# A change to a kernel

A Trainium2 kernel in raw Bass. Each change is traced through the code before it is run; then its result is given, and at the end why.

## The inputs

From the reference program:

~~~python
kernel_name = 'mk_gnn_preln_d4_gnn_r32_650ca6'
~~~

The reference program's inputs, by name, type and shape:

~~~text
x: float32 [3125, 128]
src: int32 [100000]
dst: int32 [100000]
L0_gnn_W1: float32 [128, 256]
L0_gnn_b1: float32 [256]
L0_gnn_W2: float32 [256, 128]
L0_gnn_b2: float32 [128]
L0_gnn_eps: float32 []
L1_gnn_W1: float32 [128, 128]
L1_gnn_b1: float32 [128]
L1_gnn_W2: float32 [128, 128]
L1_gnn_b2: float32 [128]
L2_gnn_W1: float32 [4, 128, 128]
L2_gnn_b1: float32 [4, 128]
L2_gnn_W2: float32 [4, 128, 128]
L2_gnn_b2: float32 [4, 128]
L2_gnn_gamma: float32 [4, 128]
L2_gnn_beta: float32 [4, 128]
L3_gnn_l1_w: float32 [3, 128, 128]
L3_gnn_l1_b: float32 [3, 128]
L3_gnn_bn_gamma: float32 [384]
L3_gnn_bn_beta: float32 [384]
L3_gnn_l2_w: float32 [3, 384, 128]
L3_gnn_l2_b: float32 [3, 128]
L3_gnn_fp_w: float32 [384, 128]
L3_gnn_fp_b: float32 [128]
~~~

## The kernel

This version passes the check below. Parts that the changes do not touch are left out, as marked.

~~~python
from contextlib import ExitStack
import concourse.bass as bass
from concourse import mybir
F32 = mybir.dt.float32
BF16 = mybir.dt.bfloat16
F16 = mybir.dt.float16
I32 = mybir.dt.int32
ALU = mybir.AluOpType
ACT = mybir.ActivationFunctionType
AX = mybir.AxisListType
P = 128
CH = 128
GC = 2
# ... lines 14 to 18 left out
GW = 20
# ... lines 20 to 38 left out
def build(nc, a, out):
    N, D = a["x"].shape
    E = a["src"].shape[0]
    assert D == P
    PN = divisor(N, P)
# ... lines 44 to 46 left out
    BT = 5
    HT = (NT - 1) // 2
    G = -(-E // GE)
    G = -(-G // (2 * HG)) * 2 * HG
# ... lines 51 to 53 left out
    NCH = G * GC
# ... lines 55 to 58 left out
    KWS = [NTP + r * NT for r in RESTS]
# ... lines 60 to 64 left out
    PD = PN + 1
# ... lines 66 to 72 left out
    HC = HG * GC
    assert (2 * HC) % RING == 0 and HC >= RING + HG and HC % 2 == 0 and NCH % 2 == 0
    LAYERS = a["L2_gnn_W1"].shape[0]
    FW = P + 2
# ... lines 77 to 79 left out
    SPANS, j0 = [], 0
# ... lines 81 to 85 left out
    NC = len(SPANS)
    SPANS3, j0 = [], 0
# ... lines 88 to 94 left out
    with ctx:
# ... lines 96 to 101 left out
        RW = KR * GE
        OHW = -(-KWP // 64) * 64
        IOW = sum(KWS[:3]) + P
        SRW = max(RW, HC * P // 2)
        FTW = (STEPS + 1) * 16
        ADJ = sb("ADJ", [P, NT, AW], BF16)
        HPb = sb("HPb", [P, max(NT * 2 * FW + 2048, RING * OHW + 2 * HC * P + NT * GW, 8 * RW, 60 * P)], BF16)[:, :]
        XRf = sb("XRf", [P, max(NT * P, RW + SRW + sum(KWS[:2]) // 2 + 8 + P // 2 + GW * NT // 2 + FTW)], F32)[:, :]
        Zf = sb("Zf", [P, max(NT * P, 3 * NCH + (NCH + HC) // 2, 25 * P)], F32)[:, :]
        HP = HPb[:, 0:NT * 2 * FW].bitcast(F16).rearrange("p (t q f) -> p t q f", t=NT, q=2)
# ... lines 112 to 122 left out
        STW = sb("STW", [P, 4 * P], F32)
# ... lines 124 to 144 left out
        DI = small(NT)
        DEG = small(NT)
# ... lines 147 to 149 left out
        RS = small(NT)
        NBI = small(NT)
# ... lines 152 to 208 left out
        XRES = [XRf[:, j * P:(j + 1) * P] for j in range(NT)]
        XRES[0:6] = [Zf[:, j * P:(j + 1) * P] for j in range(6)]
        XRES[6], XRES[7], XRES[15] = (Zf[:, 3 * NCH + k * P:3 * NCH + (k + 1) * P] for k in range(3))
        MOVED = (0, 1, 2, 3, 4, 5, 6, 7, 15)
# ... lines 213 to 220 left out
        HB = Zf[:, 0:NT * P].bitcast(F16).rearrange("p (t q f) -> p t q f", t=NT, q=2)
# ... lines 222 to 228 left out
        di_d, s1_d = (dram(n, [N], F32) for n in ("di_d", "s1_d"))
# ... lines 230 to 234 left out
        s_in, s_w1, s_w, s_x, s_base, s_const, s_pad, s_rows = (sem("s_" + n) for n in
                                                          ("in", "w1", "w", "x", "base", "const", "pad", "rows"))
        s_dve0, s_dve1, s_act1, s_pool0 = (sem(n) for n in ("s_dve0", "s_dve1", "s_act1", "s_pool0"))
# ... lines 238 to 251 left out
        ev = {p: {n: sem(f"{p}_{n}") for n in ("agg red hi hp " + more).split()}
# ... lines 253 to 265 left out
        s_dout, s_dib, s_inv = sem("s_dout"), sem("s_dib"), sem("s_inv")
        s_dt, s_home = sem("s_dt"), sem("s_home")
# ... lines 268 to 281 left out
        def program(role, e):
# ... lines 283 to 298 left out
            if act:
# ... lines 300 to 309 left out
                e.dma_start(B_L0[:, :], a["L0_gnn_b1"].rearrange("(k p) -> p k", p=P),
                            allow_slow_non_contiguous=True).then_inc(s_w, 16)
                for q, n in enumerate(("b1", "b2", "gamma", "beta")):
                    e.dma_start(B_L2[:, q, :], a["L2_gnn_" + n].rearrange("l p -> p l"),
                                allow_slow_non_contiguous=True).then_inc(s_w, 16)
                for q, n in enumerate(("l1_b", "bn_gamma", "bn_beta", "l2_b")):
                    v = a["L3_gnn_" + n]
                    v = v.rearrange("q p -> p q") if len(v.shape) == 2 else v.rearrange("(q p) -> p q", p=P)
                    e.dma_start(B_L3[:, q, :], v, allow_slow_non_contiguous=True).then_inc(s_w, 16)
# ... lines 319 to 427 left out
            if sp:
                e.wait_ge(s_in, 16 * n_in)
                e.wait_ge(s_pad, 3)
                e.dma_start(base_d[0:G].rearrange("(k q) -> q k", k=KR),
                            dst_i[0:QG, :].rearrange("p (k e) -> p k e", k=KR)[:, :, 0],
                            allow_slow_non_contiguous=True).then_inc(s_base, 16)
                e.dma_start(base_d[G:G + 1].rearrange("(o n) -> o n", o=1), FL[0:1, 3:4]).then_inc(s_base, 16)
                e.wait_ge(s_base, 32)
                e.dma_start(ST[0:QG, 1, 0:KR].bitcast(I32), base_d[1:G + 1].rearrange("(k q) -> q k", k=KR),
                            allow_slow_non_contiguous=True).then_inc(s_base, 16)
# ... lines 438 to 440 left out
                e.dma_start(XS[0:PN], a["x"].rearrange("(t p) f -> p t f", p=PN)).then_inc(s_x, 16)
# ... lines 442 to 529 left out
        def first_norm(role, e, line, xs):
# ... lines 531 to 559 left out
            def low(tiles):
                for j in tiles:
                    e.wait_ge(E0["hi"], 2 * j + 3)
                    e.tensor_tensor(PIECES[j][0:PN, 1, :], ZSLOT[j % 6][0:PN], PIECES[j][0:PN, 0, :], ALU.subtract)\
                     .then_inc(E0["hp"], 1)
            def root():
                e.wait_ge(stats, 1)
                e.activation(SDV[0:PN], var, ACT.Sqrt, bias=EPSC[0:PN]).then_inc(sd, 1)
            def high(tiles):
                for j in tiles:
# ... lines 570 to 572 left out
                    if j >= 6:
                        e.wait_ge(E0["hp"], j - 4)
                    e.activation(PIECES[j][0:PN, 0, :], xs[0:PN, j, :], ACT.Relu, bias=NBI[0:PN, j:j + 1],
                                 scale=RS[0:PN, j:j + 1]).then_inc(E0["hi"], 1)
                    e.activation(ZSLOT[j % 6][0:PN], xs[0:PN, j, :], ACT.Relu, bias=NBI[0:PN, j:j + 1],
                                 scale=RS[0:PN, j:j + 1]).then_inc(E0["hi"], 1)
            return statistics, moments, scales, low, root, high
        def quick_build(role, e, after):
# ... lines 581 to 587 left out
            if role == "dve":
# ... lines 589 to 642 left out
                def part_a():
                    e.wait_ge(s_rowc, 6)
                    line(e.tensor_copy(PTH[:, 0:NCH], PT))
                    line(e.memset(PTH[:, NCH:NCH + HC], 0.0))
# ... lines 647 to 678 left out
            if role == "sp":
                def part_a():
# ... lines 681 to 688 left out
                    e.dma_start(col(flag_d), TMP[0:NT, 0:1], allow_slow_non_contiguous=True).then_inc(s_base, 16)
# ... lines 690 to 694 left out
            if role == "pe":
                def step(i, q):
# ... lines 697 to 710 left out
                def part_a():
                    with e.Fori(0, QS) as i:
                        step(i, 0)
                    with e.Fori(QS, PART_B) as i:
                        step(i, 1)
                def part_b():
                    with e.Fori(PART_B, 2 * QS) as i:
                        step(i, 1)
                    for q in range(2, KR):
                        with e.Fori(q * QS, (q + 1) * QS) as i:
                            step(i, q)
            if role == "act":
# ... lines 723 to 753 left out
                def part_b():
                    load_bases(PART_B - 1, 2)
                    e.wait_ge(s_x, 16)
# ... lines 757 to 765 left out
        def general_build(role, e):
# ... lines 767 to 774 left out
            if role == "dve":
# ... lines 776 to 780 left out
                e.wait_ge(s_x, 16)
# ... lines 782 to 788 left out
                def one_hots(w, c, k):
                    e.wait_ge(s_gox, w * NCH + c + 1)
# ... lines 791 to 794 left out
                for w in line.loop(GWN, 3):
                    line.sync()
                    e.wait_ge(s_goh, w * 2 * NCH + 2)
# ... lines 798 to 800 left out
                    with e.Fori(0, NCH // 2) as c:
                        for k in range(2):
                            one_hots(w, c * 2 + k, k)
                    e.wait_ge(s_gox, w * NCH + NCH + 2)
                    e.wait_ge(s_glo, w * 16 + 16)
                    acc = ACC[0:PD].rearrange("p (d t) -> p t d", t=NT)
                    hi = ADJ[0:PD, :, bass.ds(w * GW, GW)]
                    line(e.tensor_copy(hi, acc))
                    line.sync()
                    line(e.tensor_tensor(LOB[0:PD], acc, hi, ALU.subtract))
                line.sync()
            if role == "pe":
                def product(w, c, k, first, last):
                    e.wait_ge(s_goh, (w * NCH + c + 1) * 2 + 2)
                    e.matmul(ACC, OHG[k], OHK[k][:, 0:KV], start=first, stop=last,
                             skip_group_check=True).then_inc(s_gox, 1)
                with e.Fori(0, GWN) as w:
                    e.wait_ge(s_gline, w * 3 + 6)
                    product(w, 0, 0, True, False)
                    with e.Fori(0, NCH // 2 - 1) as c:
                        for k in range(2):
                            product(w, c * 2 + 1 + k, 1 - k, False, False)
                    product(w, NCH - 1, 1, False, True)
# ... lines 824 to 857 left out
        def layers(role, e, general, line):
            pe, act, dve, pool, sp = (role == r for r in ("pe", "act", "dve", "pool", "sp"))
            done = lambda s, n: e.wait_ge(s, n + 1)
            if pool:
                def home():
                    done(ev["L0"]["agg"], NC)
                    done(ev["L1a"]["hp"], NC)
                    for j in MOVED:
                        e.tensor_copy(XR[0:PN, j, :], XRES[j][0:PN]).then_inc(s_home, 1)
# ... lines 867 to 874 left out
            if dve:
# ... lines 876 to 881 left out
                n = SPANS[0][1]
# ... lines 883 to 888 left out
            def block(b):
                t = slice(b * BT, (b + 1) * BT) if isinstance(b, int) else bass.ds(b * BT, BT)
                return Zn[0:PN, t, :], HP[0:PN, t, 0, 0:P], HP[0:PN, t, 1, 0:P]
            ONE_SUM = ("L1a", "L2")
            def high_part(ph, b, z=None):
                zb, hi, lo = block(b)
                e.activation(hi, zb if z is None else z, ACT.Copy, scale=1.0 if ph in ONE_SUM else 1 / LOW)\
                 .then_inc(ev[ph]["hi"], 1)
            def low_part(ph, b, n, z=None):
                done(ev[ph]["hi"], n)
                zb, hi, lo = block(b)
                e.scalar_tensor_tensor(out=lo, in0=hi, scalar=-1.0 if ph in ONE_SUM else -LOW,
                                       in1=zb if z is None else z, op0=ALU.mult, op1=ALU.add)\
                 .then_inc(ev[ph]["hp"], 1)
            def tile_of(X, j):
                return X[0:PN, bass.ds(j, 1), :].rearrange("p o f -> p (o f)")
            def span(v, c):
                j0, n = SPANS[c]
                return v[:, j0 * PN:(j0 + n) * PN]
            def first_of(v, c, spans=SPANS):
                return v[:, 0:spans[c][1] * PN]
            def rows_of(v, c, spans=SPANS):
                n = spans[c][1]
                return v[0:PN, 0:n * P].rearrange("p (t f) -> p t f", f=P)
            def tiles_of(c, spans=SPANS):
                j0, n = spans[c]
                return range(j0, j0 + n)
            def sums(g, c, bank=0):
                return [first_of(PS[:, bank + 2 * (g % 2) + q, :], c) for q in range(2)]
            def each(v, c, spans=SPANS):
                j0, n = spans[c]
                return v[0:PN, j0:j0 + n].rearrange("p (t o) -> p t o", o=1).broadcast_to([PN, n, P])
            def sum_tiles(E_, H, c, accs, turned, group, before, spans=SPANS):
# ... lines 922 to 933 left out
                if general:
# ... lines 935 to 943 left out
                    e.sem_inc(E_["agg"], 1)
                else:
                    mm.then_inc(E_["agg"], 1)
            def turn_back(E_, c, off=0):
                done(E_["red"], c + 1)
                done(E_["x"], off + c)
                for m in range(SPANS[c][1]):
                    mm = e.transpose(PS[0:PN, 6, m * P:(m + 1) * P], GAT[:, m * PN:(m + 1) * PN], IDF[:, :])
                mm.then_inc(E_["tr"], 1)
            def di(j):
                return DI[0:PN, bass.ds(j, 1)]
            def z_of(j):
                return Zf[0:PN, bass.ds(j * P, P)]
            first_tile = {j0: c for c, (j0, n) in enumerate(SPANS)}
            E0 = ev["L0"]
            E1, E1b, E2 = ev["L1a"], ev["L1b"], ev["L2"]
            s_stat1, s_sd1, s_rs1 = s_ln[1]
# ... lines 961 to 966 stand in the diff
                    e.wait_ge(s_xg, 16)
                    statistics(range(NT))
                    moments()
                    scales()
                    low(range(NT))
                if act:
                    e.wait_ge(s_xg, 16)
                    root()
                    high(range(NT))
            if sp:
                if not general:
# ... lines 978 to 989 stand in the diff
                    e.dma_start(DT[0:NT, 0:nt * PN], deg_d[:, cols]).then_inc(s_dt, 16)
                    e.wait_ge(s_dt, k + 32)
                    if general:
                        done(E0["dg"], DG * c + 1)
# ... lines 994 to 1013 stand in the diff
                    line(e.tensor_scalar(z, z, 0.0, None, ALU.max))
                    line.sync()
                    e.tensor_reduce(MX[0:PN, ts], z, AX.X, ALU.max, negate=True).then_inc(E0["z"], 1)
                    if c == 0:
# ... lines 1018 to 1023 stand in the diff
                    line.sync()
                    for j in tiles_of(c):
# ... lines 1026 to 1032 stand in the diff
                    line(e.tensor_scalar(DIL[0:PN, ts], DI[0:PN, ts], LOW, None, ALU.mult))
                    line.sync()
                    line(e.tensor_tensor(RS[0:PN, ts], RS[0:PN, ts], DIL[0:PN, ts], ALU.mult))
                    line.sync()
                    line(e.scalar_tensor_tensor(out=NBI[0:PN, ts], in0=MV[0:PN, ts, 0], scalar=-1.0, in1=RS[0:PN, ts],
                                                op0=ALU.mult, op1=ALU.mult))
                    line.sync()
                    e.sem_inc(s_rs1, 1)
                    done(E0["ex"], j0 + nt)
                    for m, j in enumerate(tiles_of(c)):
                        line(e.tensor_scalar(z[:, m, :], XRES[j][0:PN], RS[0:PN, j:j + 1], NBI[0:PN, j:j + 1],
                                             ALU.mult, ALU.add))
                    line.sync()
# ... lines 1046 to 1057 stand in the diff
                    done(E0["zt"], n)
                    done(E0["d1"], 2 * c)
                    e.activation(first_of(GAT, c), first_of(ZT, c), ACT.Copy, scale=EPS0).then_inc(E0["ez"], 1)
                    for m in range(2):
                        done(E0["d1"], 2 * c + m + 1)
                        if m == 0:
# ... lines 1064 to 1069 stand in the diff
                                     accum_out=SE[0:PN, j:j + 1]).then_inc(E0["ex"], 1)
                        done(E0["ex"], j + 1)
                    e.wait_ge(s_stat1, n)
                    line(e.activation(SDV[0:PN, ts], MV[0:PN, ts, 1], ACT.Sqrt, bias=EPSC[0:PN]))
# ... lines 1074 to 1083 stand in the diff
                    done(E0["red"], c + 1)
                    done(E0["rg"], 2 * c + m)
                    e.matmul(first_of(HIDP, c), WB[:, m * P:(m + 1) * P], first_of(GAT, c), start=True, stop=True)\
                     .then_inc(E0["d1"], 1)
                def outputs0(c, m):
                    done(E0["rg"], 2 * c + m + 1)
                    if m == 0:
                        done(E0["z"], c)
                    for k in range(SPANS[c][1]):
                        mm = e.matmul(OUTP[0:PN, k * P:(k + 1) * P], HID[:, k * PN:(k + 1) * PN],
# ... lines 1094 to 1107 stand in the diff
                        for q in range(2):
                            mm = e.matmul(ZT[:, k * PN:(k + 1) * PN], PIECES[j][0:PN, q, :], IDB[0:PN, 0:PN],
# ... lines 1110 to 1118 stand in the diff
                        mm.then_inc(E0["dg"], 1)
                e.wait_ge(s_w, 16 * N_CONST)
                for c, (j0, nt) in enumerate(SPANS):
                    if c < 2:
                        e.wait_ge(s_adj, 1 + 2 * c)
                    if c >= 2:
                        done(E0["red"], c - 1)
                    acc = first_of(ACC0[c % 2], c)
                    for t in range(NT):
# ... lines 1128 to 1138 stand in the diff
                    if general:
                        for j in range(j0, j0 + nt):
                            for t in range(NT):
                                remainder_landed(0, j * NT + t + 1)
                                for q in range(2):
                                    mm = e.matmul(acc[:, (j - j0) * PN:(j - j0 + 1) * PN], PIECES[t][0:PN, q, :],
                                                  LOT[0:PN, 0:PN], start=False, stop=True, skip_group_check=True)
                                mm.then_inc(s_lom, 1)
                        e.wait_ge(s_lom, (j0 + nt) * NT + 1)
                        e.sem_inc(E0["agg"], 1)
                    else:
                        mm.then_inc(E0["agg"], 1)
# ... lines 1151 to 1161 stand in the diff
                e.wait_ge(s_inv, 1)
                line(e.tensor_copy(INVC, PS[:, 7, 0:1]))
                line.sync()
# ... lines 1165 to 1171 stand in the diff
                    done(E1["agg"], n)
                    done(E1["d1"], n - 1)
                    e.scalar_tensor_tensor(out=first_of(GAT, c), in0=sums(c, c)[0], scalar=1 / LOW,
                                           in1=first_of(DIB, c), op0=ALU.mult, op1=ALU.mult).then_inc(E1["red"], 1)
                    done(E1["d2"], n)
                    done(E1b["hi"], n - 1)
# ... lines 1178 to 1183 stand in the diff
                    for j in tiles_of(c):
                        xj = tile_of(XR, j)
# ... lines 1186 to 1192 stand in the diff
                    done(E1["d1"], n)
                    done(E1["d2"], n - 1)
# ... lines 1195 to 1200 stand in the diff
                def hidden(c):
                    done(E1["red"], c + 1)
                    e.matmul(first_of(PS[:, 4, :], c), WL1[:, 0], first_of(GAT, c), start=True, stop=True)\
                     .then_inc(E1["d1"], 1)
                def outputs(c):
                    done(E1["rg"], c + 1)
                    done(E1["z"], c)
                    for m in range(SPANS[c][1]):
                        mm = e.matmul(PS[0:PN, 5, m * P:(m + 1) * P], HID[:, m * PN:(m + 1) * PN], WL1[:, 1],
                                      start=True, stop=True)
                    mm.then_inc(E1["d2"], 1)
                e.wait_ge(s_sc[2], 1)
                e.matmul(PS[:, 7, 0:1], INV[0:1, :], ONEC[0:1, :], start=True, stop=True).then_inc(s_inv, 1)
                for c in range(NC):
                    def before(t):
# ... lines 1216 to 1222 stand in the diff
                            outputs(c - 1)
                    if c >= 2:
                        done(E1["red"], c - 1)
                    elif c == 0:
                        done(E0["red"], NC - 1)
                    acc = sums(c, c)[0]
                    sum_tiles(E1, HP, c, (acc, acc), False, 1, before)
            if dve:
                e.wait_ge(s_inv, 2)
                for c in range(NC):
                    n = c + 1
                    j0, nt = SPANS[c]
                    ts = slice(j0, j0 + nt)
# ... lines 1236 to 1240 left out
                    for m, j in enumerate(tiles_of(c)):
                        xj = tile_of(XR, j)
                        line(e.scalar_tensor_tensor(out=xj, in0=PS[0:PN, 6, m * P:(m + 1) * P], scalar=DI[0:PN, j:j + 1],
# ... lines 1244 to 1246 left out
                    for j in tiles_of(c):
                        line(stats_of(j))
                    line.sync()
                    for j in tiles_of(c):
# ... lines 1251 to 1254 left out
                    line(e.reciprocal(RS[0:PN, ts], SDV[0:PN, ts]))
                    line.sync()
                    line(e.tensor_scalar(RS[0:PN, ts], RS[0:PN, ts], LOW, None, ALU.mult))
                    line.sync()
                    line(e.scalar_tensor_tensor(out=NBI[0:PN, ts], in0=MV[0:PN, ts, 0], scalar=-1.0, in1=RS[0:PN, ts],
# ... lines 1260 to 1262 left out
                    z = rows_of(HIDN, c)
                    for m, j in enumerate(tiles_of(c)):
                        line(e.tensor_scalar(z[:, m, :], tile_of(XR, j), RS[0:PN, j:j + 1], NBI[0:PN, j:j + 1],
# ... lines 1266 to 1268 left out
                    e.scalar_tensor_tensor(out=HP[0:PN, ts, 1, 0:P], in0=z, scalar=0.0, in1=HP[0:PN, ts, 0, 0:P],
                                           op0=ALU.max, op1=ALU.subtract).then_inc(s_hp2, 1)
            if act:
                e.wait_ge(s_inv, 2)
                for c in range(NC):
                    n = c + 1
                    j0, nt = SPANS[c]
                    ts = slice(j0, j0 + nt)
                    done(E1b["agg"], n)
                    done(E1b["red"], n - 1)
                    e.activation(first_of(LOS, c), sums(NC + c, c)[1], ACT.Copy, scale=INVL).then_inc(E1b["lo"], 1)
                    e.wait_ge(s_stat, n)
                    e.activation(SDV[0:PN, ts], MV[0:PN, ts, 1], ACT.Sqrt, bias=EPSC[0:PN]).then_inc(s_sd, 1)
                    e.wait_ge(s_rs, n)
                    for j in tiles_of(c):
                        e.activation(HP[0:PN, j, 0, 0:P], tile_of(XR, j), ACT.Relu, bias=NBI[0:PN, j:j + 1],
                                     scale=RS[0:PN, j:j + 1]).then_inc(s_hi2, 1)
            if pe:
                for c in range(NC):
                    def before(t):
# ... lines 1289 to 1292 left out
                        if c == 0 and t in first_tile:
                            done(E1b["hp"], first_tile[t] + 1)
# ... lines 1295 to 1298 left out
                    else:
                        done(E1["red"], NC - 1 + c)
                    sum_tiles(E1b, HB, c, sums(NC + c, c), False, 2, before)
            if sp:
# ... lines 1303 to 1306 left out
                def rows_out(v, x):
                    e.dma_start(v.rearrange("(t p) -> p t", p=PN), x[0:PN], allow_slow_non_contiguous=True)\
                     .then_inc(s_dout, 16)
                def row_piece(v, r):
                    e.dma_start(ROWP[0:PN], bcast(v[r * PIECE:(r + 1) * PIECE], PN)).then_inc(s_dout, 16)
                done(E0["d2"], NC)
# ... lines 1313 to 1315 left out
                row_piece(di_d, 0)
# ... lines 1317 to 1319 left out
                for r in range(1, NB):
                    e.wait_ge(s_dout, 17 * (r + 1))
                    row_piece(di_d, r)
# ... lines 1323 to 1327 left out
                e.wait_ge(s_dout, 102)
                rows_out(s1_d, DEG)
            def bias2(q, l):
                return B_L2[:, q, bass.ds(l, 1)]
            def zc_of(j):
                return Zf[:, bass.ds(j * PN, PN)]
            def turned_block(b):
                return RB[b % 2][0:PN, 0:BT * P].rearrange("p (t f) -> p t f", f=P)
            if dve:
                absolute(e, line, SDV[:, 0:LAYERS], B_L2[:, Q_GA, :])
                absolute(e, line, RS[:, 0:LAYERS], B_L2[:, Q_BE, :])
                line.sync()
                line(e.scalar_tensor_tensor(out=SDV[:, 0:LAYERS], in0=SDV[:, 0:LAYERS], scalar=N ** 0.5,
                                            in1=RS[:, 0:LAYERS], op0=ALU.mult, op1=ALU.add))
# ... lines 1342 to 1344 left out
                line(e.reciprocal(RS[:, 0:LAYERS], SDV[:, 0:LAYERS]))
# ... lines 1346 to 1350 left out
            def row_sum(r, t):
                if t == 0:
                    e.wait_ge(s_dout, 33 + 17 * r)
                line(e.tensor_tensor_reduce(out=JUNK[0:PN], in0=ADJ[0:PN, t, r * PIECE:(r + 1) * PIECE],
                                            in1=ROWP[0:PN], scale=1.0, scalar=0.0, op0=ALU.mult,
                                            op1=ALU.add, accum_out=SUMS[0:PN, t, r:r + 1]))
                line.sync()
                if t == NT - 1:
                    if general:
                        rest_of_row_sums(3 + LAYERS, r)
                    if r < NB - 1:
                        e.sem_inc(s_dout, 1)
# ... lines 1363 to 1409 left out
            def rest_of_row_sums(group, r):
                for j in line.loop(BT, 3 * NT):
                    for t in line.loop(NT, 3):
                        line.sync()
                        remainder_landed(group, (r * BT + j) * NT + t + 1)
                        line(e.tensor_tensor(STW[0:PN, 0:PN], LOT[0:PN, 0:PN], ROWP[0:PN, bass.ds(j * PN, PN)], ALU.mult))
                        line.sync()
                        line(e.tensor_reduce(STW[0:PN, PN:PN + 1], STW[0:PN, 0:PN], AX.X, ALU.add))
                        line.sync()
                        to = SUMS[0:PN, bass.ds(t, 1), r]
                        line(e.tensor_tensor(to, to, STW[0:PN, PN:PN + 1], ALU.add))
                        line.sync()
                        e.sem_inc(s_lom, 1)
            def close_row_sums():
                line.sync()
                line(e.tensor_reduce(DEG[0:PN], SUMS[0:PN], AX.X, ALU.add))
                line.sync()
                line(e.tensor_tensor(DEG[0:PN], DEG[0:PN], DI[0:PN], ALU.mult))
                line.sync()
                e.sem_inc(s_dout, 1)
            def layer2(l, last):
                base = l * NC
                if dve:
                    if isinstance(l, int) and l == 0:
                        e.wait_ge(s_hp2, NC)
                    else:
                        done(E2["hp"], l * NB)
                    settle()
                    for c in range(NC):
                        n = base + c + 1
                        done(E2["d2"], n)
                        e.tensor_scalar(span(Zf, c), first_of(P2, c), bias2(Q_B2, l), None, ALU.add)\
                         .then_inc(E2["z"], 1)
                        done(E2["z"], n)
                        line(e.bn_stats(STATS[:, 0, c, :], span(Zf, c)))
# ... lines 1445 to 1460 left out
                    if not last:
                        up = RS[:, bass.ds(l, 1)]
# ... lines 1463 to 1472 left out
                if act:
                    for c in range(NC):
                        n = base + c + 1
                        done(E2["agg"], n)
                        done(E2["d1"], n - 1)
                        e.activation(first_of(STW, c), first_of(AG[c % 2], c), ACT.Copy, scale=CF)\
                         .then_inc(E2["red"], 1)
                        done(E2["d1"], n)
                        done(E2["d2"], n - 1)
                        settle()
                        e.activation(first_of(HID, c), first_of(P1, c), ACT.Relu, bias=bias2(Q_B1, l))\
                         .then_inc(E2["rg"], 1)
                    e.wait_ge(s_bn["var"], l + 1)
                    e.activation(BNS, BNM[:, 1:2], ACT.Sqrt, bias=EPSC).then_inc(s_bn["sd"], 1)
                    e.wait_ge(s_bn["ab"], l + 1)
                    def relu(b):
                        zb = Zf[:, b * BT * PN:(b + 1) * BT * PN]
                        e.activation(zb, zb, ACT.Relu, bias=BNB[:, 0:1], scale=BNA[:, 0:1]).then_inc(s_bn["rel"], 1)
# ... lines 1491 to 1504 left out
            def sum_span(l, c, before):
# ... lines 1506 to 1508 left out
                sum_tiles(E2, HP, c, (acc, acc), False, 3 + l, before)
# ... lines 1510 to 1516 left out
            def next_span(l):
                def before(t):
                    if t % BT == 0:
                        if t // BT + 1 < NB:
                            turn_block(l, t // BT + 1)
                        done(E2["hp"], l * NB + t // BT + 1)
                return before
            def rest_of_layer(l):
                def hidden(c):
                    done(E2["red"], l * NC + c + 1)
                    e.matmul(first_of(P1, c), WB[:, 0:P], first_of(STW, c), start=True, stop=True)\
                     .then_inc(E2["d1"], 1)
                def outputs(c):
                    done(E2["rg"], l * NC + c + 1)
                    done(E2["z"], l * NC + c)
                    e.matmul(first_of(P2, c), WB[:, P:2 * P], first_of(HID, c), start=True, stop=True)\
                     .then_inc(E2["d2"], 1)
# ... lines 1534 to 1550 left out
                e.wait_ge(E2["d2"], (l + 1) * NC + 1)
# ... lines 1552 to 1562 left out
            RSU, NBU = MX, SE
            RB3 = [PS[:, 0:2, :].rearrange("p b c -> p (b c)"), PS[:, 2:4, :].rearrange("p b c -> p (b c)")]
            MINE3 = BT - 1
            def third_norm():
                def low(b):
# ... lines 1568 to 1575 left out
                    ts = slice(b * BT, (b + 1) * BT)
                    e.scalar_tensor_tensor(out=HP[0:PN, ts, 1, 0:P], in0=zb, scalar=0.0, in1=HP[0:PN, ts, 0, 0:P],
                                           op0=ALU.max, op1=ALU.subtract).then_inc(E3["hp"], 1)
                for b in range(NB):
                    ts = slice(b * BT, (b + 1) * BT)
# ... lines 1581 to 1584 left out
                    e.sem_inc(E2["hp"], 1)
# ... lines 1586 to 1609 left out
            def third_high(b):
                ts = slice(b * BT, (b + 1) * BT)
                e.wait_ge(s_stat3, b + 1)
                e.activation(SDV[0:PN, ts], MV[0:PN, ts, 1], ACT.Sqrt, bias=EPSC[0:PN]).then_inc(s_sd3, 1)
# ... lines 1614 to 1618 left out
                for m in range(BT):
                    j = b * BT + m
                    e.activation(HP[0:PN, j, 0, 0:P], tile_of(XR, j), ACT.Relu, bias=NBI[0:PN, j:j + 1],
                                 scale=RS[0:PN, j:j + 1]).then_inc(E3["hi"], 1)
                if b:
                    done(E3["hp"], b)
                for m in range(MINE3):
                    j = b * BT + m
                    e.activation(GZ[0:PN, m * P:(m + 1) * P], tile_of(XR, j), ACT.Relu, bias=NBI[0:PN, j:j + 1],
                                 scale=RS[0:PN, j:j + 1]).then_inc(s_z3, 1)
# ... lines 1629 to 1696 left out
            VA, BR, CA = HPf[:, 9 * P:15 * P], HPf[:, 15 * P:18 * P], HPf[:, 21 * P:23 * P]
# ... lines 1698 to 1702 left out
            if sp:
                done(E2["d2"], NC * LAYERS)
                e.wait_ge(s_dout, 118)
# ... lines 1706 to 1757 left out
            if dve:
                for c in range(NC + 1):
# ... lines 1760 to 1791 left out
                    e.scalar_tensor_tensor(out=HB[0:PN, j0:j0 + nt, 1, :], in0=HB[0:PN, j0:j0 + nt, 0, :], scalar=-LOW,
                                           in1=z, op0=ALU.mult, op1=ALU.add).then_inc(E3b["hp"], 1)
# ... lines 1794 to 1800 left out
            if act:
                for c in range(NC + 1):
# ... lines 1803 to 1816 left out
                    for m, j in enumerate(tiles_of(k, SPANS3)):
                        e.activation(HID[0:PN, m * P:(m + 1) * P], tile_of(XR, j), ACT.Relu, bias=NBU[0:PN, j:j + 1],
                                     scale=RSU[0:PN, j:j + 1]).then_inc(E3["ht"], 1)
                    row()
                    done(E3["z"], n)
                    e.activation(HB[0:PN, j0:j0 + nt, 0, :], rows_of(HIDN, k, SPANS3), ACT.Copy, scale=1 / LOW)\
                     .then_inc(E3b["hi"], 1)
# ... lines 1824 to 1915 left out
                                done(E3b["hp"], first_tile3[t] + 1)
# ... lines 1917 to 1921 left out
            if act:
                def join(c):
                    done(E3b["agg"], c + 1)
                    done(E3b["y"], c)
                    e.activation(first_of(GAT, c), sums(c, c, 4)[1], ACT.Copy, scale=1 / LOW).then_inc(E3b["lo"], 1)
                join(0)
                join(1)
                for j in range(3):
                    e.wait_ge(s_vt, j + 1)
                    line(e.copy(L2T[:, j].rearrange("p g n -> p (g n)"), PS[:, prep[j], 0:3 * P]))
                    line(e.activation(BBR[:, j * P:(j + 1) * P], IDF[:, :], ACT.Identity,
                                      bias=B_L3[:, R_B2, j:j + 1], scale=0.0))
# ... lines 1934 to 1944 left out
                e.activation(SDV[:, 0:3], MV[:, 0:3, 1], ACT.Sqrt, bias=EPSC).then_inc(s_bn["sd"], 1)
                e.wait_ge(s_bn["ab"], LAYERS + 1)
            if dve:
# ... lines 1948 to 1979 left out
                def scaled():
# ... lines 1981 to 1984 left out
                    scale = CA[:, 0:P].rearrange("p (o n) -> p o n", o=1).broadcast_to([P, 2, P])
# ... lines 1986 to 2039 left out
            if act:
# ... lines 2041 to 2046 left out
                def high(j, k, n):
                    e.wait_ge(s_vd, n + 2)
                    e.activation(HB[0:PN, bass.ds(j, 1), 0, :].rearrange("p o f -> p (o f)"),
                                 S3[k % 2][0:PN, 2 * P:3 * P], ACT.Copy, scale=di(j)).then_inc(Ec["hi"], 1)
# ... lines 2051 to 2068 left out
            if dve:
# ... lines 2070 to 2075 left out
                def post(j, k, n):
# ... lines 2077 to 2086 left out
                    hi, lo = (HB[0:PN, bass.ds(j, 1), q, :].rearrange("p o f -> p (o f)") for q in range(2))
                    e.scalar_tensor_tensor(out=lo, in0=hi, scalar=-LOW, in1=ZS[0:PN], op0=ALU.mult, op1=ALU.add)\
                     .then_inc(Ec["hp"], 1)
# ... lines 2090 to 2096 left out
            if sp:
                all_stored()
                for c, (j0, nt) in enumerate(SPANS):
                    done(Ec["x"], c)
                    e.dma_start(rows_of(HID, c), q1_d[j0:j0 + nt].rearrange("t p f -> p t f")).then_inc(s_q1l, 16)
                for c, (j0, nt) in enumerate(SPANS):
                    done(Ed["x"], NC + c + 1)
                    e.dma_start(out[j0 * PN:(j0 + nt) * PN].rearrange("(t p) f -> p t f", p=PN),
                                rows_of(O3[c % 2], c)).then_inc((s_q1, s_q1b)[c % 2], 16)
                for k in range(2):
                    out_landed(k, (NC + 1 - k) // 2)
            if dve:
                for c in range(NC):
# ... lines 2110 to 2125 left out
                    e.scalar_tensor_tensor(out=HP[0:PN, j0:j0 + nt, 1, 0:P], in0=HP[0:PN, j0:j0 + nt, 0, 0:P],
                                           scalar=-LOW, in1=z, op0=ALU.mult, op1=ALU.add).then_inc(Ed["hp"], 1)
# ... lines 2128 to 2143 left out
            if act:
                e.wait_ge(s_inv, 4)
                all_stored()
                for c in range(NC):
# ... lines 2148 to 2151 left out
                    e.activation(first_of(LOS, c), sums(c, c)[1], ACT.Copy, scale=1 / LOW).then_inc(Ec["lo"], 1)
                    done(Ec["z"], n)
                    e.activation(HP[0:PN, j0:j0 + nt, 0, 0:P], rows_of(HIDN, c), ACT.Copy, scale=1 / LOW)\
                     .then_inc(Ed["hi"], 1)
                for c in range(NC):
# ... lines 2157 to 2159 left out
                    e.activation(first_of(LOS, c), sums(NC + c, c)[1], ACT.Copy, scale=INVL).then_inc(Ed["lo"], 1)
# ... lines 2161 to 2176 left out
                            done(Ed["hp"], first_tile[t] + 1)
# ... lines 2178 to 2222 left out
~~~

## The check

Each version is built for the chip and then run in the instruction-level simulator with its race detector on. The run must end, and the outputs must be finite and agree with the reference within bounds. A version can fail by a data race, a semaphore race, a deadlock, NaN or inf, wrong values, a read of memory that it has not written, or a refusal by the build. The simulator fills memory that was never written with NaN and refuses most reads of bytes that still belong to an earlier tile. The race detector takes semaphore waits and drains, with what follows from them, as order. Queue order serves between TensorE's matmuls and transposes, except in the row-tile case below; on another engine it does not order a compute instruction's write after an earlier compute instruction's read, whatever the distance. It also counts as data races, when nothing orders them, two engines on one PSUM bank and 32-partition quadrant, reads included; two matmuls from different row tiles of one tiling mode into one bank and quadrant; and two Pool instructions in which different Q7 cores both read or both write the same 16 partitions, the cores being counted from each operand's start partition. A wait on an engine's compute instruction covers its earlier compute instructions. Most reads of SBUF or PSUM bytes last written under another tensor's name are refused, padding included.

## Change 1, to the kernel above

~~~diff
--- before.py
+++ after.py
@@ -961,6 +961,8 @@
             ACC0 = [PS[:, 1, :], PS[:, 0, :]]
             ZT, HIDP, OUTP, DEGP = (PS[:, b, :] for b in (2, 3, 5, 6))
             DG = 2 if general else 1
+            def degree_landed(c, p):
+                return 16 * ((1 + DG) * c + max(0, c - 1) + 2 + p)
             if general:
                 statistics, moments, scales, low, root, high = first_norm(role, e, line, XIN)
                 if dve:
@@ -978,12 +980,14 @@
                     e.wait_ge(s_add, G + 2 * HG)
                     e.wait_ge(s_mv, G + 2)
                 xt = a["x"].rearrange("(t p) f -> p t f", p=PN)
-                for v, j0, n in ((Zf, 0, 6), (Zf[:, 3 * NCH:], 6, 2), (XRf[:, 8 * P:], 8, 7),
-                                 (Zf[:, 3 * NCH + 2 * P:], 15, 1), (XRf[:, 16 * P:], 16, 9)):
-                    e.dma_start(v[0:PN, 0:n * P].rearrange("p (t f) -> p t f", f=P), xt[:, j0:j0 + n, :]).then_inc(s_x, 16)
+                def di_out(c, s):
+                    j0, nt = SPANS[c]
+                    e.wait_ge(s_rs1, c + 1)
+                    e.dma_start(di_d[j0 * PN:(j0 + nt) * PN].rearrange("(t p) -> p t", p=PN), DI[0:PN, j0:j0 + nt],
+                                allow_slow_non_contiguous=True).then_inc(s, 16)
                 for c, (j0, nt) in enumerate(SPANS):
                     cols = slice(j0 * PN, (j0 + nt) * PN)
-                    k = 16 * (2 + (DG - 1)) * c
+                    k = degree_landed(c, 0) - 32
                     e.dma_start(deg_d[:, cols].rearrange("(o t) d -> o t d", o=1), ADJ[PN:PD, :, cols]).then_inc(s_dt, 16)
                     e.wait_ge(s_dt, k + 16)
                     done(E0["dg"], DG * c)
@@ -994,20 +998,27 @@
                         e.dma_start(DT[0:NT, 0:nt * PN],
                                     lo_d[PN:PD, :, cols].rearrange("o t d -> (o t) d")).then_inc(s_dt, 16)
                         e.wait_ge(s_dt, k + 48)
+                    if c == 0:
+                        for v, j, n in ((Zf, 0, 6), (Zf[:, 3 * NCH:], 6, 2), (XRf[:, 8 * P:], 8, 7),
+                                        (Zf[:, 3 * NCH + 2 * P:], 15, 1), (XRf[:, 16 * P:], 16, 9)):
+                            e.dma_start(v[0:PN, 0:n * P].rearrange("p (t f) -> p t f", f=P), xt[:, j:j + n, :])\
+                             .then_inc(s_x, 16)
+                    else:
+                        di_out(c - 1, s_dt)
+                        e.wait_ge(s_dt, k + 16 * (2 + DG))
             if dve:
                 e.wait_ge(s_w, 16 * N_CONST)
                 line(e.memset(CF, 1 / LOW))
-                for c, (j0, nt) in enumerate(SPANS):
-                    n = c + 1
-                    ts = slice(j0, j0 + nt)
-                    done(E0["agg"], n)
-                    done(E0["ez"], n)
+                def gathered(c):
+                    done(E0["agg"], c + 1)
+                    done(E0["ez"], c + 1)
                     e.tensor_tensor(first_of(GAT, c), first_of(ACC0[c % 2], c), first_of(GAT, c), ALU.add)\
                      .then_inc(E0["red"], 1)
-                    done(E0["dg"], DG * n)
-                    line(e.tensor_scalar(DEG[0:PN, ts], DEGP[0:PN, ts], 1.0, None, ALU.add))
-                    done(E0["d2"], n)
+                def answered(c):
+                    j0, nt = SPANS[c]
+                    ts = slice(j0, j0 + nt)
                     z = rows_of(STW, c)
+                    done(E0["d2"], c + 1)
                     line(e.tensor_tensor(z, rows_of(OUTP, c), BB[0:PN].rearrange("p (o f) -> p o f", o=1)
                                          .broadcast_to([PN, nt, P]), ALU.add))
                     line.sync()
@@ -1018,6 +1029,8 @@
                         e.wait_ge(s_x, 96)
                     for m, j in enumerate(tiles_of(c)):
                         line(e.tensor_tensor(XRES[j][0:PN], XRES[j][0:PN], z[:, m, :], ALU.add))
+                    done(E0["dg"], DG * (c + 1))
+                    line(e.tensor_scalar(DEG[0:PN, ts], DEGP[0:PN, ts], 1.0, None, ALU.add))
                     line.sync()
                     for j in tiles_of(c):
                         line(e.bn_stats(LNS[0:PN, j, :], XRES[j][0:PN]))
@@ -1026,7 +1039,11 @@
                         line(e.bn_aggr(MV[0:PN, j, :], LNS[0:PN, j, :]))
                     line.sync()
                     e.sem_inc(s_stat1, 1)
-                    e.wait_ge(s_sd1, n)
+                def normed(c):
+                    j0, nt = SPANS[c]
+                    ts = slice(j0, j0 + nt)
+                    z = rows_of(STW, c)
+                    e.wait_ge(s_sd1, c + 1)
                     line(e.reciprocal(RS[0:PN, ts], SDV[0:PN, ts]))
                     line(e.reciprocal(DI[0:PN, ts], TMP[0:PN, ts]))
                     line.sync()
@@ -1046,12 +1063,23 @@
                     done(E1["hi"], j0 + nt)
                     e.scalar_tensor_tensor(out=HP[0:PN, ts, 1, 0:P], in0=z, scalar=0.0, in1=HP[0:PN, ts, 0, 0:P],
                                            op0=ALU.max, op1=ALU.subtract).then_inc(E1["hp"], 1)
+                for c in range(NC):
+                    gathered(c)
+                    if c:
+                        normed(c - 1)
+                    answered(c)
+                normed(NC - 1)
                 e.sem_inc(s_dout, 1)
                 e.wait_ge(s_soft, 1)
                 line(e.tensor_tensor(TMP[0:PN], MX[0:PN], SE[0:PN], ALU.subtract))
                 line.sync()
             if act:
                 e.wait_ge(s_w, 16 * N_CONST)
+                def high_parts(c):
+                    e.wait_ge(s_rs1, c + 1)
+                    for j in tiles_of(c):
+                        e.activation(HP[0:PN, j, 0, 0:P], XRES[j][0:PN], ACT.Relu, bias=NBI[0:PN, j:j + 1],
+                                     scale=RS[0:PN, j:j + 1]).then_inc(E1["hi"], 1)
                 for c, (j0, nt) in enumerate(SPANS):
                     n = c + 1
                     ts = slice(j0, j0 + nt)
@@ -1064,6 +1092,8 @@
                             done(E0["d2"], c)
                         e.activation(first_of(HID, c), first_of(HIDP, c), ACT.Relu, bias=B_L0[:, m:m + 1], scale=1 / LOW)\
                          .then_inc(E0["rg"], 1)
+                    if c:
+                        high_parts(c - 1)
                     done(E0["z"], n)
                     for m, j in enumerate(tiles_of(c)):
                         e.activation(EXPD[0:PN], rows_of(STW, c)[:, m, :], ACT.Exp, bias=MX[0:PN, j:j + 1],
@@ -1074,10 +1104,7 @@
                     line(e.activation(TMP[0:PN, ts], DEG[0:PN, ts], ACT.Sqrt))
                     line.sync()
                     e.sem_inc(s_sd1, 1)
-                    e.wait_ge(s_rs1, n)
-                    for j in tiles_of(c):
-                        e.activation(HP[0:PN, j, 0, 0:P], XRES[j][0:PN], ACT.Relu, bias=NBI[0:PN, j:j + 1],
-                                     scale=RS[0:PN, j:j + 1]).then_inc(E1["hi"], 1)
+                high_parts(NC - 1)
                 e.activation(SE[0:PN], SE[0:PN], ACT.Ln).then_inc(s_soft, 1)
             if pe:
                 def hidden0(c, m):
@@ -1094,14 +1121,15 @@
                                       WB[:, (2 + m) * P:(3 + m) * P], start=(m + k == 0), stop=(m == 1), skip_group_check=True)
                     if m == 1:
                         mm.then_inc(E0["d2"], 1)
-                def dense0(c, t):
-                    if t == 4:
+                def dense0(c, step):
+                    if step == 1:
                         hidden0(c, 0)
-                    if t == 9:
+                    if step == 2:
                         outputs0(c, 0)
                         hidden0(c, 1)
-                    if t == 15:
+                    if step == 3:
                         outputs0(c, 1)
+                        degrees(c)
                 def turned_z(c):
                     done(E0["ez"], c)
                     for k, j in enumerate(tiles_of(c)):
@@ -1110,9 +1138,10 @@
                                           start=(q == 0), stop=(q == 1))
                     mm.then_inc(E0["zt"], 1)
                 def degrees(c):
-                    done(E0["z"], c)
+                    if c:
+                        e.wait_ge(s_stat1, c)
                     for p in range(DG):
-                        e.wait_ge(s_dt, 16 * ((1 + DG) * c + 2 + p))
+                        e.wait_ge(s_dt, degree_landed(c, p))
                         for k, j in enumerate(tiles_of(c)):
                             mm = e.matmul(DEGP[0:PN, j:j + 1], DT[0:NT, k * PN:(k + 1) * PN], ONEB[0:NT], start=(p + k == 0),
                                           stop=(p == DG - 1), skip_group_check=True)
@@ -1128,11 +1157,9 @@
                         if c == 0:
                             done(E0["hp"], t + 1)
                         else:
-                            dense0(c - 1, t)
+                            dense0(c - 1, {3: 1, 7: 2, 12: 3}.get(t))
                         if t == 20:
                             turned_z(c)
-                        if t == 22:
-                            degrees(c)
                         for q in range(2):
                             mm = e.matmul(acc, PIECES[t][0:PN, q, :], ADJ[0:PN, t, j0 * PN:(j0 + nt) * PN],
                                           start=(t + q == 0), stop=(t + q == NT), skip_group_check=general)
@@ -1151,11 +1178,14 @@
             s_stat, s_sd, s_hi2, s_rs, s_hp2 = s_ln[2]
             DIB, HIDN = LOS, STW
             if sp:
-                e.wait_ge(s_dout, 1)
-                e.dma_start(di_d.rearrange("(t p) -> p t", p=PN), DI[0:PN], allow_slow_non_contiguous=True)\
-                 .then_inc(s_dout, 16)
-                e.wait_ge(s_dout, 17)
                 for c, (j0, nt) in enumerate(SPANS):
+                    if c == 0:
+                        done(E0["agg"], NC)
+                        done(E0["dg"], DG * NC)
+                    if c == 1:
+                        e.wait_ge(s_dout, 1)
+                        di_out(NC - 1, s_dout)
+                        e.wait_ge(s_dout, 17)
                     done(E1["red"], c)
                     e.dma_start(first_of(DIB, c), bcast(di_d[j0 * PN:(j0 + nt) * PN])).then_inc(s_dib, 16)
             if dve:
@@ -1165,7 +1195,6 @@
                 line(e.tensor_scalar(INVL, INVC, 1 / LOW, None, ALU.mult))
                 line.sync()
                 e.sem_inc(s_inv, 1)
-                e.wait_ge(s_home, len(MOVED))
                 for c in range(NC):
                     n = c + 1
                     e.wait_ge(s_dib, 16 * n)
@@ -1178,6 +1207,8 @@
                     j0, nt = SPANS[c]
                     z = rows_of(HIDN, c)
                     e.tensor_tensor(z, rows_of(PS[:, 5, :], c), each(DI, c), ALU.mult).then_inc(E1["z"], 1)
+                    if c == 0:
+                        e.wait_ge(s_home, len(MOVED))
                     done(E1b["hi"], n)
                     e.scalar_tensor_tensor(out=HB[0:PN, j0:j0 + nt, 1, :], in0=HB[0:PN, j0:j0 + nt, 0, :], scalar=-LOW,
                                            in1=z, op0=ALU.mult, op1=ALU.add).then_inc(E1b["hp"], 1)
@@ -1186,7 +1217,6 @@
                         line(e.scalar_tensor_tensor(out=xj, in0=xj, scalar=TMP[0:PN, j:j + 1], in1=WL1[0:PN, 2],
                                                     op0=ALU.add, op1=ALU.add))
             if act:
-                e.wait_ge(s_home, len(MOVED))
                 for c in range(NC):
                     n = c + 1
                     j0, nt = SPANS[c]
@@ -1195,6 +1225,8 @@
                     e.activation(first_of(HID, c), first_of(PS[:, 4, :], c), ACT.Relu, bias=B_L1[:, :])\
                      .then_inc(E1["rg"], 1)
                     done(E1["z"], n)
+                    if c == 0:
+                        e.wait_ge(s_home, len(MOVED))
                     e.activation(HB[0:PN, j0:j0 + nt, 0, :], rows_of(HIDN, c), ACT.Copy, scale=1 / LOW)\
                      .then_inc(E1b["hi"], 1)
             if pe:
@@ -1216,7 +1248,7 @@
                         if c == 0 and t in first_tile:
                             done(E1["hp"], first_tile[t] + 1)
                         if c == 0:
-                            dense0(NC - 1, {2: 4, 5: 9, 8: 15}.get(t))
+                            dense0(NC - 1, {2: 1, 4: 2, 7: 3}.get(t))
                         if c and t == 4:
                             hidden(c - 1)
                         if c and t == 11:
~~~

### Trace

1. The hunks, in order.
 - `degree_landed(c, p)` is added; it gives counts of s_dt.
 - SP: the five x loads (into Zf and XRf, on s_x) move behind the first DT load. `di_out(c - 1, s_dt)` stores DI per span to di_d. k changes.
 - DVE: the span loop is split into `gathered`, `answered` and `normed`, touching GAT, STW, XRES, DEG, MV, RS, DI and HP. They run as gathered(c), normed(c-1), answered(c). The DEG read of bank 6 moves after the XRES add.
 - ACT: the HP high parts become `high_parts(c - 1)`, run inside span c.
 - PE: dense0 uses steps 1 to 3 at t = 3, 7, 12. `degrees` (DEGP, bank 6) moves into step 3 and waits on s_stat1.
 - SP in L1: the whole DI store becomes the last span only, before broadcast 1. New waits on agg and dg precede broadcast 0.
 - DVE and ACT in L1: the s_home wait moves inside the first trip.
 - PE in L1: dense0(NC-1) runs at t = 2, 4, 7.

2. s_dt counts, with DG = 1. Span 0: k = 0, deg_d out gives 16 and DT in gives 32. Span 1: degree_landed(1,0) = 16*(2+0+2) = 64, so k = 32; the store gives 48, DT gives 64, di_out(0) gives 80, and the wait is k + 48 = 80. Span 2: degree_landed = 16*(4+1+2) = 112, k = 80. Each increment is waited for before the next DMA on s_dt is issued. For DG = 2, span 1: k = 48, then 64, 80, 96, and di_out gives 112 = k + 16*4. The counts close, with no mixing of increments.

3. s_x: XS adds 16 and the five loads add 80, giving the `e.wait_ge(s_x, 96)` of DVE. Can the move of the loads hang? They follow deg_d out and `done(E0["dg"], 0)`, which asks for value 1, the level the other done waits use for "nothing finished yet". DVE first asks for x in answered(0). PE reaches outputs0(0,1) before it asks for DT in degrees(0). No cycle.

4. Deadlock over the skew, for c = 1. normed(0) needs s_sd1 >= 1, set by ACT span 0 after answered(0). It then raises s_rs1 and needs E1["hi"] from high_parts(0), which ACT issues in span 1 after both rg of span 1. Those need hidden0(1,0) and hidden0(1,1), which PE issues in span 2 at t = 3 and 7. They need gathered(1), which precedes normed(0), and `done(E0["z"], 1)`, from answered(0). Span 2 itself needs `done(E0["red"], 1)`, from gathered(0). PE then runs outputs0(1,1) and degrees(1), which asks s_stat1 >= 1, from answered(0). SP in iteration 1 loads DT before di_out(0), so DT(1) does not wait on normed(0). No cycle. The last span is the same with dense0(NC-1) in the L1 loop: at t = 0 and later first tiles PE asks for E1["hp"] of early spans only, which normed has already been able to issue.

5. Bank 6. degrees(c) with c >= 1 waits s_stat1 >= c, raised after answered(c-1) read DEGP and synced. DVE waits `done(E0["dg"], DG * (c + 1))` before its read. PE and DVE are ordered; the new start flag clears bits only, and earlier columns have been read.

6. STW, the one buffer `z = rows_of(STW, c)`, always from column 0. What orders span c's first write after span c-1's last read? The last read in normed(c-1) is
`e.scalar_tensor_tensor(out=HP[0:PN, ts, 1, 0:P], in0=z, ...).then_inc(E1["hp"], 1)`.
The next DVE work is answered(c):
`done(E0["d2"], c + 1)` and `line(e.tensor_tensor(z, rows_of(OUTP, c), ...))`, which writes STW.
No `line.sync()` and no wait on E1["hp"] stands between them. The only candidate is the d2 wait.

7. Does d2 follow that read? Take c = 1. E0["d2"] for span 1 comes from outputs0(1,1). PE's waits ahead of it include rg of span 1, z of span 0, red up to gathered(1), zt/ez links and the s_dt wait of degrees(0). The rg come from ACT before high_parts(0). gathered(1) is issued before normed(0), so its red increment covers only DVE work ahead of normed(0). z of span 0 is earlier still. None follows the E1["hp"] increment of normed(0).

8. How was it ordered earlier? In the old loop the tensor_tensor with `.then_inc(E0["red"], 1)` of span 1 came after span 0's final STT. hidden0(1,0) waited on that red and d2 followed from it, so the d2 wait covered the read. The skew puts gathered(c) in front of normed(c-1) and cuts that chain.

9. Could a different wait serve? The waits inside normed, s_sd1, E0["ex"], E1["hi"] and the last `line.sync()`, all precede the STT. The s_x wait in span 0 does not recur, and E0["dg"] comes after the z write. For the last span, PE's E1["hp"] waits cover low spans only: step 3 at t = 7 has met only the spans whose first tile is at or below 7, not NC-2. The body of `line` is left out, but its use with separate `line.sync()` calls shows no wait in a plain call. The check says that queue order on an engine other than TensorE does not order a compute instruction's write after an earlier compute instruction's read. The Trainium skill's VectorE page says that the pipeline drain after an operation is not a data-visibility fence. The pair is therefore unordered for c = 1, and again for later c.

10. Other STW accesses. ACT's Exp reads of span c-1 are covered by `done(E0["ex"], j0 + nt)` in normed(c-1). The tensor_scalar writes are synced before the STT. Only the STT read is loose.

11. DI and di_d: DI of span c-1 is synced before s_rs1, and di_out waits for that; SP waits for each store to land before a broadcast reads it. The last span is stored in the trip before broadcast 1, so the ordering closes with `e.wait_ge(s_dout, 17)`. For DVE, s_dout rises once before it, so 1 + 16 = 17.

12. s_home: the HB writes into Zf stay behind the moved wait on both ACT and DVE, and GAT, HID and STW precede it without touching Zf. This closes.

13. Weighing. The counts, waits for progress and bank 6 hold. The STW write of answered(1) against the STT read of normed(0) has no ordering on any schedule, and it is met inside L0. The values would probably be right in queue order, so the forecast is a reported data race on STW.

Verdict before the run: it fails with a data race (chance of passing: 14 in 100).

### Result

The version failed with a data race.

~~~text
RaceCondition: Single-core race (core 0)
WRITE(STW) without proper synchronization with prior op READ(STW) which is DVE instruction #1401, but this WRITE is only synchronized with DVE instructions through #1400.
Prior Instruction I-30207 : DVE TensorScalarPtr wait:S[L1a_hi]>=5 out=[dt.float16@HPb_set+130:[[8548, 125], [260, 4], [1, 128]]] in=[dt.float32@STW_set:[[512, 125], [1, 512]], 0, dt.float16@HPb_set:[[8548, 125], [260, 4], [1, 128]]] op0=AluOpType.max reverse0=False op1=AluOpType.subtract reverse1=False apply_transpose=False is_tensor_scalar_addr=False is_scalar_tensor_tensor=True is_tensor_tensor_scan=False negate_second_output=False  update:S[L1a_hp]++1
Current Instruction I-30209 : DVE TensorTensor wait:S[L0_d2]>=3 out=[dt.float32@STW_set:[[512, 125], [1, 512]]] in=[dt.float32@PS_set+2560:[[4096, 125], [1, 512]], dt.float32@BB_set:[[128, 125], [0, 4], [1, 128]]] op=AluOpType.add  update:S[s_dve1]++1
~~~

## Trying a fix

Step 7 of the trace found this fault. READ #1401, the scalar_tensor_tensor that raises L1a_hp, is normed(0); the WRITE waiting for `L0_d2` >= 3 is answered(1), covered only through #1400. A repair must put a wait for L1a_hp or an explicit drain of VectorE between normed(c-1) and answered(c).

~~~diff
--- before.py
+++ after.py
@@ -1068,4 +1068,5 @@
                     if c:
                         normed(c - 1)
+                        done(E1["hp"], c)
                     answered(c)
                 normed(NC - 1)
~~~

Each normed raises E1["hp"] once, so `done(E1["hp"], c)` covers normed(0) to normed(c-1), the last read of STW before the next write. The awaited instruction is already issued and its own waits do not depend on answered(c), so no cycle arises. Later increments follow the wait on the same engine. The main risk is a second race hidden behind this one, in the moved x loads, the early DIB broadcast or the banks in L1. Chance of passing: 82 in 100.

The patched version passed the check.

The run confirms that waiting on L1a_hp orders the STW pair and that no second fault shows in the simulator; the patched version was not run on a chip. The patch cures the fault and keeps the skew. The "must" of the try is too strict about the place: the wait could instead stand on PE before the `m == 1` matmuls of outputs0(c, 1), whose d2 would then carry the order. That variant was not run.

## Why change 1 failed

The rule comes from the check: off TensorE, queue order does not order a compute instruction's write after an earlier compute instruction's read.

Whether a chip would be harmed is not settled by these runs, which are the simulator's. The stale same-engine reads that the Trainium skill's VectorE page reports are reads after writes; this pair is a write after a read.

The trace in hindsight. The forecast was right, and steps 6 to 8 decided it. One clause is too wide: step 4's "early spans only" holds for the first tiles up to t = 7, and later first tiles ask for the later spans; dense0(NC-1) is issued by then, so its "no cycle" stands.

The s_dt counts recount as 64 and 80 for span 1 and 112 for span 2 with DG = 1, and 112 after di_out in the trip of span 1 with DG = 2.

Step 9 left the body of `line` unseen; the message settles it for this pair. Step 12 rests on buffer placements for GAT and HID that are left out. Step 13's "probably be right in queue order" is a guess about values that no run shows. The pass of the patched version, with one added wait, supports the closed checks on counts, progress and bank 6.

To carry over. When a loop is skewed so that one stage of the next span is issued before the last stage of the previous one, retrace each semaphore chain that ordered the reuse of a shared buffer: an increment issued before the last read no longer covers it, and under this check queue order between compute instructions on an engine other than TensorE does not replace it.
